# A change to a kernel

A Trainium2 kernel in Tile. Each change is traced through the code before it is run; then its result is given, and at the end why.

## The reference

~~~python
import numpy as np
import jax
import jax.numpy as jnp
def _softmax(x, axis=-1):
    return jax.nn.softmax(x, axis=axis)
def _gelu(x):
    return jax.nn.gelu(x, approximate=True)
def _silu(x):
    return jax.nn.silu(x)
def _sigmoid(x):
    return jax.nn.sigmoid(x)
def _layernorm(x, axis=-1, eps=1e-05):
    m = jnp.mean(x, axis=axis, keepdims=True)
    v = jnp.var(x, axis=axis, keepdims=True)
    return (x - m) / jnp.sqrt(v + eps)
def _scatter_add(tgt, idx, src, axis=0):
    return tgt.at[idx].add(src)
def _segment_sum(src, seg, n):
    return jax.ops.segment_sum(src, seg, n)
kernel_name = 'mk_prb_d1_jaxref_r2_d10c29'
def setup_inputs(seed: int=0):
    np.random.seed(seed)
    _w = jnp.asarray
    def _L0_attn_setup():
        import jax, jax.numpy as jnp
        import numpy as np
        B, S, D, H = (4, 1024, 512, 16)
        HD = D // H
        key = jax.random.key(seed)
        ks = jax.random.split(key, 5)
        s = 1.0 / np.sqrt(D)
        return {'x': jax.random.normal(ks[0], (B, S, D), dtype=jnp.float32), 'W_attn': jax.random.normal(ks[1], (D, 3 * D), dtype=jnp.float32) * s, 'b_attn': jnp.zeros((3 * D,), dtype=jnp.float32), 'W_proj': jax.random.normal(ks[2], (D, D), dtype=jnp.float32) * s, 'b_proj': jnp.zeros((D,), dtype=jnp.float32)}
    _L0_attn_in = _L0_attn_setup()
    def _L0_ffn_setup():
        import jax, jax.numpy as jnp
        import numpy as np
        BLOCK = 16
        _GRID = jnp.array([0.0, 0.5, 1.0, 1.5, 2.0, 3.0, 4.0, 6.0], dtype=jnp.float32)
        _MID = jnp.array([0.25, 0.75, 1.25, 1.75, 2.5, 3.5, 5.0], dtype=jnp.float32)
        def fp4_quant_dequant(x):
            shape = x.shape
            xb = x.reshape(shape[:-1] + (shape[-1] // BLOCK, BLOCK))
            scale = jnp.max(jnp.abs(xb), axis=-1, keepdims=True) / 6.0
            scale = jnp.maximum(scale, jnp.float32(1e-12))
            xn = xb / scale
            idx = jnp.searchsorted(_MID, jnp.abs(xn))
            q = _GRID[idx] * jnp.sign(xn) * scale
            return q.reshape(shape)
        def fp4_linear(x, w):
            xq = fp4_quant_dequant(x)
            wq = fp4_quant_dequant(w)
            return jnp.einsum('bsk,nk->bsn', xq, wq)
        key = jax.random.key(seed)
        k1, k2, k3, k4 = jax.random.split(key, 4)
        H, I = (512, 1408)
        x = jax.random.normal(k1, (4, 2048, H), dtype=jnp.float32)
        w_gate = jax.random.normal(k2, (I, H), dtype=jnp.float32) * 0.02
        w_up = jax.random.normal(k3, (I, H), dtype=jnp.float32) * 0.02
        w_down = jax.random.normal(k4, (H, I), dtype=jnp.float32) * 0.02
        return {'x': x, 'w_gate': w_gate, 'w_up': w_up, 'w_down': w_down}
    _L0_ffn_in = _L0_ffn_setup()
    _d = {'L0_attn_x': _L0_attn_in['x'], 'L0_attn_W_attn': _L0_attn_in['W_attn'], 'L0_attn_b_attn': _L0_attn_in['b_attn'], 'L0_attn_W_proj': _L0_attn_in['W_proj'], 'L0_attn_b_proj': _L0_attn_in['b_proj'], 'L0_ffn_w_gate': _L0_ffn_in['w_gate'], 'L0_ffn_w_up': _L0_ffn_in['w_up'], 'L0_ffn_w_down': _L0_ffn_in['w_down']}
    _x0 = _d['L0_attn_x']
    _d['L0_attn_x'] = jax.random.normal(jax.random.fold_in(jax.random.key(seed), 1), (8, 1024, 512), dtype=_x0.dtype)
    del _x0
    return _d
def reference(L0_attn_x, L0_attn_W_attn, L0_attn_b_attn, L0_attn_W_proj, L0_attn_b_proj, L0_ffn_w_gate, L0_ffn_w_up, L0_ffn_w_down):
    def _L0_attn_ref(x, W_attn, b_attn, W_proj, b_proj):
        import jax, jax.numpy as jnp
        import numpy as np
        B, S, D, H = (4, 1024, 512, 16)
        HD = D // H
        Bx, Sx, Dx = x.shape
        qkv = x @ W_attn + b_attn
        q, k, v = jnp.split(qkv, 3, axis=-1)
        q = q.reshape(Bx, Sx, H, HD).transpose(0, 2, 1, 3)
        k = k.reshape(Bx, Sx, H, HD).transpose(0, 2, 1, 3)
        v = v.reshape(Bx, Sx, H, HD).transpose(0, 2, 1, 3)
        att = jnp.einsum('bhqd,bhkd->bhqk', q, k) * HD ** (-0.5)
        causal = jnp.tril(jnp.ones((Sx, Sx), dtype=bool))
        att = jnp.where(causal[None, None], att, -jnp.inf)
        att = jax.nn.softmax(att, axis=-1)
        y = jnp.einsum('bhqk,bhkd->bhqd', att, v)
        y = y.transpose(0, 2, 1, 3).reshape(Bx, Sx, Dx)
        return y @ W_proj + b_proj
    def _L0_ffn_ref(x, w_gate, w_up, w_down):
        import jax, jax.numpy as jnp
        import numpy as np
        BLOCK = 16
        _GRID = jnp.array([0.0, 0.5, 1.0, 1.5, 2.0, 3.0, 4.0, 6.0], dtype=jnp.float32)
        _MID = jnp.array([0.25, 0.75, 1.25, 1.75, 2.5, 3.5, 5.0], dtype=jnp.float32)
        def fp4_quant_dequant(x):
            shape = x.shape
            xb = x.reshape(shape[:-1] + (shape[-1] // BLOCK, BLOCK))
            scale = jnp.max(jnp.abs(xb), axis=-1, keepdims=True) / 6.0
            scale = jnp.maximum(scale, jnp.float32(1e-12))
            xn = xb / scale
            idx = jnp.searchsorted(_MID, jnp.abs(xn))
            q = _GRID[idx] * jnp.sign(xn) * scale
            return q.reshape(shape)
        def fp4_linear(x, w):
            xq = fp4_quant_dequant(x)
            wq = fp4_quant_dequant(w)
            return jnp.einsum('bsk,nk->bsn', xq, wq)
        gate = fp4_linear(x, w_gate)
        y = fp4_linear(x, w_up)
        h = jax.nn.silu(gate) * y
        return fp4_linear(h, w_down)
    x = L0_attn_x
    xn = _layernorm(x, axis=-1)
    x = x + _L0_attn_ref(xn, L0_attn_W_attn, L0_attn_b_attn, L0_attn_W_proj, L0_attn_b_proj) + _L0_ffn_ref(xn, L0_ffn_w_gate, L0_ffn_w_up, L0_ffn_w_down)
    return x
_drawn_inputs = setup_inputs
def setup_inputs(seed=0):
    import zlib
    import numpy as np
    out = dict(_drawn_inputs(seed))
    spreads = {'L0_attn_b_attn': (0.0, 0.1), 'L0_attn_b_proj': (0.0, 0.1)}
    factors = {}
    for name, (base, spread) in spreads.items():
        noise = np.random.default_rng([zlib.crc32(name.encode()), seed]).standard_normal(out[name].shape)
        drawn = base * np.exp(spread * noise) if base else spread * noise
        out[name] = jnp.asarray(drawn.astype(out[name].dtype))
    for name, factor in factors.items():
        out[name] = (out[name] * factor).astype(out[name].dtype)
    return out
~~~

## The kernel

This version passes the check below. Lines that stand in the diff are not repeated here, as marked.

~~~python
import itertools
from contextlib import ExitStack
import concourse.bass as bass
import concourse.tile as tile
from concourse import mybir
from concourse.masks import make_causal_mask, make_identity
from concourse._compat import with_exitstack
F32 = mybir.dt.float32
F32R = mybir.dt.float32r
BF16 = mybir.dt.bfloat16
I32 = mybir.dt.int32
AF = mybir.ActivationFunctionType
ALU = mybir.AluOpType
AX = mybir.AxisListType
PSUM = bass.MemoryType.PSUM
DRAM = bass.MemoryType.DRAM
P = 128
HEADS = 16
BLOCK = 16
EPS = 1e-5
MASKED = -1e30
@with_exitstack
def kernel_body(
    ctx: ExitStack,
    tc: tile.TileContext,
    x: bass.AP,
    w_attn: bass.AP,
    b_attn: bass.AP,
    w_proj: bass.AP,
    b_proj: bass.AP,
    w_gate: bass.AP,
    w_up: bass.AP,
    w_down: bass.AP,
    out: bass.AP,
):
    nc = tc.nc
    B, S, D = x.shape
    I = w_gate.shape[0]
    HD = D // HEADS
    NC = D // P
    NI = I // P
    NT = S // P
    QT = 2
    QW = QT * P
    HPC = P // HD
    HU = 2
    NU = HEADS // HU
    assert NU == NT
    QG = 4
    W = QG * P
    VW = HD + 1
    AHEAD = 10
    LAG = 5
    SCALE = HD**-0.5
    CW = 4 * P
    chunks = [(c, min(CW, I - c)) for c in range(0, I, CW)]
    const = ctx.enter_context(tc.tile_pool(name="const", bufs=1))
    p1 = ctx.enter_context(tc.tile_pool(name="p1", bufs=1))
    p2 = ctx.enter_context(tc.tile_pool(name="p2", bufs=2))
    p3 = ctx.enter_context(tc.tile_pool(name="p3", bufs=3))
    p4 = ctx.enter_context(tc.tile_pool(name="p4", bufs=4))
    p5 = ctx.enter_context(tc.tile_pool(name="p5", bufs=5))
    p8 = ctx.enter_context(tc.tile_pool(name="p8", bufs=8))
    dram = ctx.enter_context(tc.tile_pool(name="dram", bufs=3, space=DRAM))
    ps_g = ctx.enter_context(tc.tile_pool(name="ps_g", bufs=6, space=PSUM))
    ps_a = ctx.enter_context(tc.tile_pool(name="ps_a", bufs=1, space=PSUM))
    ident = const.tile([P, P], F32, name="ident")
    make_identity(nc, ident)
    mask = const.tile([P, P], F32, name="mask")
    make_causal_mask(nc, mask, mask_val=MASKED)
    power = const.tile([P, 1], F32, name="power")
    nc.gpsimd.memset(power, -0.5)
    pick_f = p1.tile([P, HPC, P], F32, name="full")
    pick = const.tile([P, HPC, P], F32R, name="pick")
    nc.gpsimd.memset(pick_f, 0.0)
# ... lines 76 to 89 stand in the diff
    wgT = const.tile([P, NC, I], F32, name="wgT")
    wuT = const.tile([P, NC, I], F32, name="wuT")
# ... lines 92 to 101 stand in the diff
        nc.sync.dma_start(out=bv, in_=b_attn[2 * D : 3 * D].rearrange("(c p) -> p c", p=P))
        nc.sync.dma_start(out=bp, in_=b_proj.partition_broadcast(P))
# ... lines 104 to 110 stand in the diff
            cols = slice(half * 2 * P, (half + 1) * 2 * P)
            nc.vector.tensor_tensor(bp[:, cols], pb, bp[:, cols], ALU.add)
    def quantised(src, w, xs):
        nb = w // BLOCK
        blocks = lambda a: a.rearrange("p (n e) -> p n e", e=BLOCK)
        spread = lambda a: a.unsqueeze(2).broadcast_to([P, nb, BLOCK])
        scale = p4.tile([P, CW // BLOCK], F32, name="scale")[:, :nb]
        inv = p4.tile([P, CW // BLOCK], F32, name="inv")[:, :nb]
        nc.vector.tensor_reduce(scale, blocks(src), AX.X, ALU.max, apply_absolute_value=True)
        nc.vector.tensor_scalar(scale, scale, 1.0 / 6.0, 1e-12, ALU.mult, ALU.max)
        nc.vector.reciprocal(inv, scale)
        nc.vector.tensor_scalar_mul(inv, inv, 1.0 - 2.0**-24)
        step = p2.tile([P, CW], F32, name="step")[:, :w]
        nc.vector.tensor_tensor(blocks(xs), blocks(src), spread(inv), ALU.mult)
        nc.vector.tensor_scalar(
            step.bitcast(I32), xs.bitcast(I32), 0x7F800000, None, ALU.bitwise_and
        )
        nc.vector.tensor_scalar(step, step, 1.0, 1.5 * 2.0**22, ALU.max, ALU.mult)
        nc.vector.tensor_tensor(xs, xs, step, ALU.add)
        nc.vector.tensor_tensor(xs, xs, step, ALU.subtract)
        nc.vector.tensor_tensor(blocks(xs), blocks(xs), spread(scale), ALU.mult)
        return xs
    def transposed(dst, src, n, engine):
        pt = ps_g.tile([P, 512], F32, name="g")
# ... lines 135 to 156 stand in the diff
        nc.vector.bn_stats(stats, xt)
        nc.vector.bn_aggr(mv, stats)
        nc.vector.tensor_scalar_add(rstd, mv[:, 1:2], EPS)
        nc.gpsimd.tensor_tensor(rstd, rstd, power, ALU.pow)
        nc.vector.tensor_scalar(xt, xt, mv[:, 0:1], rstd, ALU.subtract, ALU.mult)
        return xt
    def prepare(tl, ahead=True):
        i = tl.t % QT
        xn = normed(tl)
        xq = quantised(xn, D, p1.tile([P, CW], F32, name="xs")) if ahead else None
        yield 0.0
        if i == 0:
            tl.batch.xnT = p1.tile([P, NC, QW], F32, name="xnT")
        transposed(tl.batch.xnT[:, :, i * P : (i + 1) * P], xn, NC, nc.scalar.copy)
        yield 0.5
        if ahead:
            yield from keep_quantised(tl, xq)
# ... lines 174 to 194 stand in the diff
                        nc.tensor.matmul(
                            pq[:, j, :],
                            lhsT=wa[:, c, j * P : (j + 1) * P],
                            rhs=xnT[:, c, :],
# ... lines 199 to 204 stand in the diff
                        full[:, j, :],
                        pq[:, j, :],
                        AF.Identity,
                        bias=bqk[:, s, f + j : f + j + 1],
                        scale=SCALE if s == 0 else 1.0,
                    )
                high = p1.tile([P, 2, QW], F32R, name="high")
# ... lines 212 to 225 stand in the diff
                    nc.tensor.matmul(
                        pv[:, i, :],
                        lhsT=xnT[:, c, i * P : (i + 1) * P],
                        rhs=wa[:, c, :],
# ... lines 230 to 262 stand in the diff
        NK = NT * HU
        neg = p2.tile([P, NK], F32, name="neg")
        more = p2.tile([P, NK // 2], F32, name="more")
        for t in range(NT):
            Q, i = t // QG, t % QG
            for r in range(HU):
                k = t * HU + r
                for h in range(Q + 1):
                    n = W if h < Q else (i + 1) * P
                    sc = ps_g.tile([P, W], F32, name="g")
                    nc.tensor.matmul(
                        sc[:, :n],
                        lhsT=un.qs[Q][:, r, i * P : (i + 1) * P],
                        rhs=un.ks[h][:, r, :n],
                        start=True,
                        stop=True,
                    )
                    if h == Q:
                        nc.vector.tensor_tensor(sc[:, n - P : n], sc[:, n - P : n], mask, ALU.add)
                    dst = neg[:, k : k + 1] if h == 0 else more[:, k - NK // 2 : k - NK // 2 + 1]
                    nc.vector.tensor_reduce(dst, sc[:, :n], AX.X, ALU.max, negate=True)
                    yield n * 0.00044
        nc.vector.tensor_tensor(neg[:, NK // 2 :], neg[:, NK // 2 :], more, ALU.min)
        high = p2.tile([P, NK], F32R, name="neg_high")
        nc.vector.tensor_copy(high, neg)
        sh = shifts[un.n % 2]
        parts = sh.rearrange("p i (q r e) -> p q i r e", q=2, e=HD)
        as_parts = lambda a: a.rearrange("p (q i r) -> p q i r", q=2, r=HU)
        for q in range(2):
            nc.vector.tensor_copy(parts[:, q, :, :, 0], as_parts(high.bitcast(F32))[:, q])
            nc.vector.tensor_tensor(
                parts[:, q, :, :, 1], as_parts(neg)[:, q], as_parts(high.bitcast(F32))[:, q], ALU.subtract
            )
        yield 0.6
        pt = ps_g.tile([P, W], F32, name="g")
        for i in range(QG):
            nc.tensor.transpose(pt[:, i * P : (i + 1) * P], sh[:, i, :], ident)
        un.shT = p2.tile([P, W], F32R, name="shT")
        nc.scalar.copy(un.shT, pt)
        yield 0.5
    def weigh(un):
        f, r0 = un.u * HU // HPC, un.u * HU % HPC
        for Q in range(2):
            y = ps_a.tile([P, W], F32, name="y")
            last = (Q + 1) * QG - 1
            waiting = []
            def weighted():
                spent = 0.35
                for j, r, pr, q0 in waiting:
                    h, jj = j // QG, j % QG
                    nc.tensor.matmul(
                        y[r * 2 * HD : r * 2 * HD + VW, q0:],
                        lhsT=un.vs[h][:, jj, r, :],
                        rhs=pr[:, q0:],
                        start=(j == 0),
                        stop=(j == last),
                        skip_group_check=True,
                    )
                    spent += (W - q0) * 0.00088
                return spent
            for j in range(last + 1):
                h, jj = j // QG, j % QG
                q0 = jj * P if h == Q else 0
                fresh = []
                for r in range(HU):
                    w = ps_g.tile([P, W], F32, name="g")
                    nc.tensor.matmul(
                        w[:, q0:], lhsT=pick[:, Q * HU + r, :], rhs=un.shT[:, q0:], start=True, stop=False
                    )
                    nc.tensor.matmul(
                        w[:, q0:],
                        lhsT=un.ks[h][:, r, jj * P : (jj + 1) * P],
                        rhs=un.qs[Q][:, r, q0:],
                        start=False,
                        stop=True,
                    )
                    pr = p8.tile([P, W], F32, name="pr")
                    nc.scalar.activation(pr[:, q0:], w[:, q0:], AF.Exp)
                    if h == Q:
                        nc.gpsimd.affine_select(
                            out=pr[:, q0 : q0 + P],
                            in_=pr[:, q0 : q0 + P],
                            compare_op=ALU.is_ge,
                            fill=0.0,
                            base=0,
                            pattern=[[1, P]],
                            channel_multiplier=-1,
                        )
                    fresh.append((j, r, pr, q0))
                yield (W - q0) * 0.00044 * 4
                if j % 2 == 1 and waiting:
                    yield weighted()
                    waiting = []
                waiting += fresh
            yield weighted()
# ... lines 358 to 379 stand in the diff
            transposed(job.hqT[:, : job.w // P, :], job.hq, job.w // P, nc.scalar.copy)
            yield 0.5
        def down(job):
# ... lines 383 to 402 stand in the diff
            for c in range(NC):
                nc.tensor.matmul(
                    job.g[:, : job.w],
                    lhsT=job.tl.xqT[:, c, :],
                    rhs=wT[:, c, job.i0 : job.i0 + job.w],
# ... lines 408 to 426 stand in the diff
        older = []
        while True:
            pair = [job for job in (next(stream, None), next(stream, None)) if job is not None]
            if not pair and not older:
                return
            for job in pair:
                yield from product(job, wgT)
            for job in pair:
                gated(job)
            if older:
                yield from down(older[0])
            for k, job in enumerate(pair):
                yield from product(job, wuT)
                hidden(job)
                if k == 0 and older[1:]:
                    yield from turn(older[1])
            if older[1:]:
                if not pair:
                    yield from turn(older[1])
                yield from down(older[1])
            if pair:
                yield 0.5
                yield from turn(pair[0])
# ... lines 450 to 456 stand in the diff
            nc.sync.dma_start(
                out=inv[r * HD : (r + 1) * HD],
                in_=tl.batch.inverses.rearrange("u h t -> (u h) t")
# ... lines 460 to 478 stand in the diff
            self.v = dram.tile([NT, P, HEADS, VW], F32, name="v_kept")
            self.y = dram.tile([NC, P, S], F32, name="y_kept")
            self.sums = dram.tile([NU, HU, S], F32, name="sums_kept")
            self.inverses = dram.tile([NU, HU, S], F32, name="inv_kept")
    class Job:
        def __init__(self, tl, i0, w):
            self.tl, self.i0, self.w = tl, i0, w
    class Tile:
        def __init__(self, n):
            self.n, self.b, self.t = n, n // NT, n % NT
    class Unit:
        def __init__(self, n):
# ... lines 491 to 504 stand in the diff
        spent = 0.0
        while spent < total:
            try:
                cost = next(step)
            except StopIteration:
                return
            spent += cost
            yield cost
    N = B * NT
    tiles = [Tile(n) for n in range(N)]
    units = [Unit(n) for n in range(N)]
    batches = []
    def begin(n, ahead=True):
        tl = tiles[n]
        if tl.t == 0:
# ... lines 520 to 566 stand in the diff
    "L0_attn_b_attn",
    "L0_attn_W_proj",
    "L0_attn_b_proj",
    "L0_ffn_w_gate",
    "L0_ffn_w_up",
    "L0_ffn_w_down",
]
_OUTS = [((8, 1024, 512), "float32")]
def kernel(**inputs):
    import numpy as _np
    import concourse.bacc as _bacc
    import concourse.tile as _tile
    from concourse import mybir as _mybir
    from concourse.bass_utils import run_bass_kernel_spmd as _run
    nc = _bacc.Bacc("TRN2", target_bir_lowering=False, num_devices=1)
    arrays, args = {}, []
    for name in _INS:
        a = _np.ascontiguousarray(inputs[name])
        arrays[f"in_{name}_dram"] = a
        args.append(nc.dram_tensor(f"in_{name}_dram", a.shape, _mybir.dt.from_np(a.dtype), kind="ExternalInput").ap())
    for i, (shape, dtype) in enumerate(_OUTS):
        dt = _mybir.dt.from_np(_np.dtype(dtype))
        args.append(nc.dram_tensor(f"out_{i}_dram", shape, dt, kind="ExternalOutput").ap())
    with _tile.TileContext(nc) as tc:
        kernel_body(tc, *args)
    r = _run(nc, [arrays], core_ids=[0])
    got = tuple(r.results[0][f"out_{i}_dram"] for i in range(len(_OUTS)))
    return got[0]
~~~

## The check

Each version is built for the chip and then run in the instruction-level simulator with its race detector on. The run must end, and the outputs must be finite and agree with the reference within bounds. A version can fail by a data race, a semaphore race, a deadlock, NaN or inf, wrong values, a read of memory that it has not written, or a refusal by the build. The simulator fills memory that was never written with NaN and refuses most reads of bytes that still belong to an earlier tile. Tile gives a tile its slot at its first write; tiles of one tag take their slots in the order in which the code first writes them, while other ready work may be reordered; a deadlock over slots is found when the kernel is built.

## Change 1, to the kernel above

~~~diff
--- before.py
+++ after.py
@@ -76,14 +76,13 @@
     for k in range(HPC):
         nc.gpsimd.memset(pick_f[k * HD : (k + 1) * HD, k, :], 1.0)
     nc.vector.tensor_copy(pick, pick_f)
-    shifts, v_outs = [], []
+    shifts = []
     for k in range(2):
         sh = const.tile([P, QG, P], F32, name=f"shift{k}")
         nc.gpsimd.memset(sh, 0.0)
         shifts.append(sh)
-        v = const.tile([P, QT, HEADS // 2, VW], F32, name=f"v{k}")
-        nc.gpsimd.memset(v, 1.0)
-        v_outs.append(v)
+    v_out = const.tile([P, QT, HEADS // 2, VW], F32, name="v")
+    nc.gpsimd.memset(v_out, 1.0)
     bqk = const.tile([P, 2, NC], F32, name="bqk")
     bv = const.tile([P, NC], F32, name="bv")
     bp = const.tile([P, D], F32, name="bp")
@@ -92,10 +91,35 @@
     wdT = const.tile([P, NI, D], F32, name="wdT")
     wa_in = w_attn.rearrange("(c p) f -> p c f", p=P)
     wp_in = w_proj.rearrange("(c p) f -> p c f", p=P)
-    def weights(src, col):
-        wa = p2.tile([P, NC, 2 * P], F32, name="wa")
-        nc.sync.dma_start(out=wa, in_=src[:, :, col : col + 2 * P])
-        return wa
+    clock = [0.0]
+    waiting_list = []
+    class Later:
+        def __init__(self, us, action):
+            self.due, self.action = clock[0] + us, action
+            waiting_list.append(self)
+        def now(self):
+            if self.action is not None:
+                action, self.action = self.action, None
+                action()
+    def passed(us):
+        clock[0] += us
+        for entry in [e for e in waiting_list if e.due <= clock[0]]:
+            waiting_list.remove(entry)
+            entry.now()
+    class Ring:
+        def __init__(self, pool, name, src):
+            self.pool, self.name, self.src = pool, name, src
+            self.cols = itertools.cycle(range(0, src.shape[2], 2 * P))
+            self.loaded = []
+        def load(self):
+            col = next(self.cols)
+            w = self.pool.tile([P, NC, 2 * P], F32, name=self.name)
+            nc.sync.dma_start(out=w, in_=self.src[:, :, col : col + 2 * P])
+            self.loaded.append(w)
+        def take(self):
+            return self.loaded.pop(0)
+    ring_a = Ring(p2, "wa", wa_in)
+    ring_p = Ring(p1, "wp", wp_in)
     def load_biases():
         nc.sync.dma_start(out=bqk, in_=b_attn[0 : 2 * D].rearrange("(s c p) -> p s c", p=P, c=NC))
         nc.vector.tensor_scalar_mul(bqk[:, 0, :], bqk[:, 0, :], SCALE)
@@ -104,7 +128,8 @@
         wide = p1.tile([P, NC, P], F32, name="xqT")
         nc.vector.tensor_copy(wide, bv.unsqueeze(2).broadcast_to([P, NC, P]))
         for half in range(2):
-            wp = weights(wp_in, half * 2 * P)
+            ring_p.load()
+            wp = ring_p.take()
             pb = ps_g.tile([P, 2 * P], F32, name="g")
             for c in range(NC):
                 nc.tensor.matmul(pb, lhsT=wide[:, c, :], rhs=wp[:, c, :], start=(c == 0), stop=(c == NC - 1))
@@ -135,22 +160,35 @@
         for i in range(n):
             nc.tensor.transpose(pt[:, i * P : (i + 1) * P], src[:, i * P : (i + 1) * P], ident)
         engine(dst, pt[:, : n * P].rearrange("p (n e) -> p n e", e=P))
-    def quantise_weight(src, dst):
-        rows, cols = src.shape
-        for r in range(rows // P):
-            for c in range(0, cols, CW):
-                w = min(CW, cols - c)
-                raw = p3.tile([P, CW], F32, name="hid")[:, :w]
-                nc.sync.dma_start(out=raw, in_=src[r * P : (r + 1) * P, c : c + w])
-                wq = quantised(raw, w, raw)
-                transposed(
-                    dst[:, c // P : (c + w) // P, r * P : (r + 1) * P], wq, w // P, nc.scalar.copy
-                )
-                yield 0.5
+    def weights_quantised():
+        pieces = []
+        for src, dst in ((w_gate, wgT), (w_up, wuT), (w_down, wdT)):
+            rows, cols = src.shape
+            for r in range(0, rows, P):
+                for c in range(0, cols, CW):
+                    pieces.append((src, dst, r, c, min(CW, cols - c)))
+        def load(src, dst, r, c, w):
+            raw = p3.tile([P, CW], F32, name="hid")[:, :w]
+            nc.sync.dma_start(out=raw, in_=src[r : r + P, c : c + w])
+            return raw
+        loaded = [load(*piece) for piece in pieces[:2]]
+        done = []
+        for k, piece in enumerate(pieces):
+            if k + 2 < len(pieces):
+                loaded.append(load(*pieces[k + 2]))
+            raw = loaded.pop(0)
+            done.append((piece, quantised(raw, piece[4], raw)))
+            yield 0.0
+            if k > 0 or k == len(pieces) - 1:
+                for (_, dst, r, c, w), wq in done[: 2 if k == len(pieces) - 1 else 1]:
+                    transposed(dst[:, c // P : (c + w) // P, r : r + P], wq, w // P, nc.scalar.copy)
+                done.pop(0)
+            yield 0.5
+    def load_tokens(tl):
+        tl.xt = p2.tile([P, D], F32, name="xt")
+        nc.sync.dma_start(out=tl.xt, in_=x[tl.b, tl.t * P : (tl.t + 1) * P, :])
     def normed(tl):
-        b, t = tl.b, tl.t
-        xt = p2.tile([P, D], F32, name="xt")
-        nc.sync.dma_start(out=xt, in_=x[b, t * P : (t + 1) * P, :])
+        xt = tl.xt
         stats = p4.tile([P, 6], F32, name="stats")
         mv = p4.tile([P, 2], F32, name="mv")
         rstd = p4.tile([P, 1], F32, name="rstd")
@@ -174,21 +212,29 @@
         if i == QT - 1:
             yield from project(tl.batch, tl.t // QT)
     def prepare_late(tl):
+        load_tokens(tl)
+        yield 0.1
         xn = normed(tl)
         xq = quantised(xn, D, xn)
         yield 1.0
         yield from keep_quantised(tl, xq)
+    kept = []
+    stored = []
+    def settle(entries):
+        while entries:
+            entries.pop().now()
     def keep_quantised(tl, xq):
+        settle(kept)
         xqT = p1.tile([P, NC, P], F32, name="xqT")
         transposed(xqT, xq, NC, nc.scalar.copy)
         tl.xq = dram.tile([P, NC, P], F32, name="xq_kept", bufs=AHEAD + LAG + 4)
-        nc.sync.dma_start(out=tl.xq, in_=xqT)
+        kept.append(Later(2.0, lambda: nc.sync.dma_start(out=tl.xq, in_=xqT)))
         yield 0.5
     def project(batch, g):
         xnT = batch.xnT
         for s in range(2):
             for f in range(0, NC, 2):
-                wa = weights(wa_in, s * D + f * P)
+                wa = ring_a.take()
                 pq = ps_g.tile([P, 2, QW], F32, name="g")
                 for j in range(2):
                     for c in range(NC):
@@ -199,6 +245,8 @@
                             start=(c == 0),
                             stop=(c == NC - 1),
                         )
+                ring_a.load()
+                settle(stored)
                 full = p1.tile([P, 2, QW], F32, name="full")
                 for j in range(2):
                     nc.scalar.activation(
@@ -212,14 +260,16 @@
                 low = p1.tile([P, 2, QW], F32R, name="low")
                 nc.vector.tensor_copy(high, full)
                 nc.vector.tensor_tensor(low, full, high.bitcast(F32), ALU.subtract)
-                for piece, part in ((0, high), (1, low)):
-                    nc.sync.dma_start(
-                        out=batch.qk[s, piece, f : f + 2, :, g * QW : (g + 1) * QW].rearrange("f p t -> p f t"),
-                        in_=part.bitcast(F32),
-                    )
+                def store(s=s, f=f, high=high, low=low):
+                    for piece, part in ((0, high), (1, low)):
+                        nc.sync.dma_start(
+                            out=batch.qk[s, piece, f : f + 2, :, g * QW : (g + 1) * QW].rearrange("f p t -> p f t"),
+                            in_=part.bitcast(F32),
+                        )
+                stored.append(Later(4.0, store))
                 yield 3.4
         for f in range(0, NC, 2):
-            wa = weights(wa_in, 2 * D + f * P)
+            wa = ring_a.take()
             pv = ps_g.tile([P, QT, 2 * P], F32, name="g")
             for i in range(QT):
                 for c in range(NC):
@@ -230,33 +280,34 @@
                         start=(c == 0),
                         stop=(c == NC - 1),
                     )
-            v = v_outs[f // 2]
-            nc.scalar.copy(v[:, :, :, :HD], pv.rearrange("p i (h d) -> p i h d", d=HD))
-            h0 = f * HPC
-            nc.sync.dma_start(
-                out=batch.v[g * QT : (g + 1) * QT, :, h0 : h0 + HEADS // 2, :].rearrange("t p h e -> p t h e"),
-                in_=v,
-            )
+            ring_a.load()
+            settle(stored)
+            nc.scalar.copy(v_out[:, :, :, :HD], pv.rearrange("p i (h d) -> p i h d", d=HD))
+            def store(h0=f * HPC):
+                nc.sync.dma_start(
+                    out=batch.v[g * QT : (g + 1) * QT, :, h0 : h0 + HEADS // 2, :].rearrange("t p h e -> p t h e"),
+                    in_=v_out,
+                )
+            stored.append(Later(3.0, store))
             yield 3.4
-    def load_unit(un):
-        b, u = un.b, un.u
-        f, r0 = u * HU // HPC, u * HU % HPC
+    def load_half(un, h):
+        f, r0 = un.u * HU // HPC, un.u * HU % HPC
         for name, s, pieces, lst in (("qs", 0, (0, 0, 1, 1), un.qs), ("ks", 1, (0, 1, 0, 1), un.ks)):
-            for h in range(2):
-                tl = p5.tile([P, HU, W], F32R, name=name)
-                for g, piece in enumerate(pieces):
-                    nc.sync.dma_start(
-                        out=tl.bitcast(F32)[g * HD : (g + 1) * HD],
-                        in_=un.batch.qk[s, piece, f, r0 * HD : (r0 + HU) * HD, h * W : (h + 1) * W].rearrange(
-                            "(r d) t -> d r t", d=HD
-                        ),
-                    )
-                lst.append(tl)
+            tl = p5.tile([P, HU, W], F32R, name=name)
+            for g, piece in enumerate(pieces):
+                nc.sync.dma_start(
+                    out=tl.bitcast(F32)[g * HD : (g + 1) * HD],
+                    in_=un.batch.qk[s, piece, f, r0 * HD : (r0 + HU) * HD, h * W : (h + 1) * W].rearrange(
+                        "(r d) t -> d r t", d=HD
+                    ),
+                )
+            lst.append(tl)
+    def load_values(un):
         for h in range(2):
             v = p4.tile([P, QG, HU, VW], F32, name="vs")
             nc.sync.dma_start(
                 out=v,
-                in_=un.batch.v[h * QG : (h + 1) * QG, :, u * HU : (u + 1) * HU, :].rearrange("t p h e -> p t h e"),
+                in_=un.batch.v[h * QG : (h + 1) * QG, :, un.u * HU : (un.u + 1) * HU, :].rearrange("t p h e -> p t h e"),
             )
             un.vs.append(v)
     def maxima(un):
@@ -358,22 +409,28 @@
             yu = p2.tile([P, W], F32, name="yu")
             for r in range(HU):
                 nc.scalar.copy(yu[r * 2 * HD : r * 2 * HD + VW, :], y[r * 2 * HD : r * 2 * HD + VW, :])
-            for r in range(HU):
-                rows = (r0 + r) * HD
-                nc.sync.dma_start(
-                    out=un.batch.y[f, rows : rows + HD, Q * W : (Q + 1) * W], in_=yu[r * 2 * HD : r * 2 * HD + HD, :]
-                )
-                nc.sync.dma_start(
-                    out=un.batch.sums[un.u, r : r + 1, Q * W : (Q + 1) * W],
-                    in_=yu[r * 2 * HD + HD : r * 2 * HD + VW, :],
-                )
+            def store(Q=Q, yu=yu):
+                for r in range(HU):
+                    rows = (r0 + r) * HD
+                    nc.sync.dma_start(
+                        out=un.batch.y[f, rows : rows + HD, Q * W : (Q + 1) * W],
+                        in_=yu[r * 2 * HD : r * 2 * HD + HD, :],
+                    )
+                    nc.sync.dma_start(
+                        out=un.batch.sums[un.u, r : r + 1, Q * W : (Q + 1) * W],
+                        in_=yu[r * 2 * HD + HD : r * 2 * HD + VW, :],
+                    )
+                if Q == 1:
+                    Later(8.0, invert)
+            Later(4.0, store)
             yield 0.0
-        flat = HU * S // P
-        over = lambda a: a.rearrange("r (p e) -> (r p) e", e=flat)
-        z = p2.tile([P, flat], F32, name="z")
-        nc.sync.dma_start(out=z, in_=over(un.batch.sums[un.u]))
-        nc.vector.reciprocal(z, z)
-        nc.sync.dma_start(out=over(un.batch.inverses[un.u]), in_=z)
+        def invert():
+            flat = HU * S // P
+            over = lambda a: a.rearrange("r (p e) -> (r p) e", e=flat)
+            z = p2.tile([P, flat], F32, name="z")
+            nc.sync.dma_start(out=z, in_=over(un.batch.sums[un.u]))
+            nc.vector.reciprocal(z, z)
+            Later(8.0, lambda: nc.sync.dma_start(out=over(un.batch.inverses[un.u]), in_=z))
     def network(tiles):
         def turn(job):
             job.hqT = p2.tile([P, CW // P, P], F32, name="hqT")
@@ -383,20 +440,21 @@
             tl = job.tl
             if job.i0 == 0:
                 tl.acc = ps_a.tile([P, D], F32, name="acc")
+                tl.xr = p3.tile([P, D], F32, name="res")
+                nc.sync.dma_start(out=tl.xr, in_=x[tl.b, tl.t * P : (tl.t + 1) * P, :])
+                nc.gpsimd.tensor_tensor(tl.xr, tl.xr, bp, ALU.add)
             for j in range(job.w // P):
                 i = job.i0 // P + j
                 nc.tensor.matmul(
                     tl.acc, lhsT=job.hqT[:, j, :], rhs=wdT[:, i, :], start=(i == 0), stop=(i == NI - 1)
                 )
-                if j % 2 == 1:
-                    yield 1.7
+                if j % 2 == 1 or j == job.w // P - 1:
+                    yield 0.86 * (j % 2 + 1)
             if i == NI - 1:
-                xr = p3.tile([P, D], F32, name="res")
-                nc.sync.dma_start(out=xr, in_=x[tl.b, tl.t * P : (tl.t + 1) * P, :])
-                nc.gpsimd.tensor_tensor(xr, xr, bp, ALU.add)
+                xr = tl.xr
                 nc.vector.tensor_tensor(xr, tl.acc, xr, ALU.add)
                 tl.part = dram.tile([P, D], F32, name="part_kept", bufs=NT + 6)
-                nc.sync.dma_start(out=tl.part, in_=xr)
+                Later(4.0, lambda: nc.sync.dma_start(out=tl.part, in_=xr))
             yield 0.1
         def product(job, wT):
             job.g = ps_g.tile([P, CW], F32, name="g")
@@ -408,19 +466,22 @@
                     start=(c == 0),
                     stop=(c == NC - 1),
                 )
-                if c == 1:
-                    yield 1.7
-            yield 1.7
+                if c % 2 == 1:
+                    yield 1.7 * job.w / CW
         def gated(job):
             job.hid = p3.tile([P, CW], F32, name="hid")[:, : job.w]
             nc.scalar.activation(job.hid, job.g[:, : job.w], AF.Silu)
         def hidden(job):
             nc.vector.tensor_tensor(job.hid, job.hid, job.g[:, : job.w], ALU.mult)
             job.hq = quantised(job.hid, job.w, job.hid)
+        def load(tl):
+            tl.xqT = p3.tile([P, NC, P], F32, name="xqT_in")
+            nc.sync.dma_start(out=tl.xqT, in_=tl.xq)
         def jobs():
-            for tl in tiles:
-                tl.xqT = p3.tile([P, NC, P], F32, name="xqT_in")
-                nc.sync.dma_start(out=tl.xqT, in_=tl.xq)
+            load(tiles[0])
+            for tl, following in zip(tiles, tiles[1:] + [None]):
+                if following is not None:
+                    Later(4.0, lambda following=following: load(following))
                 for i0, w in chunks:
                     yield Job(tl, i0, w)
         stream = jobs()
@@ -450,7 +511,7 @@
             older = pair
     def finish(tl):
         t = tl.t
-        yT = p2.tile([P, NC, P], F32, name="yT")
+        yT = p1.tile([P, NC, P], F32, name="yT")
         nc.sync.dma_start(out=yT, in_=tl.batch.y[:, :, t * P : (t + 1) * P].rearrange("f p t -> p f t"))
         inv = p1.tile([P, NC, P], F32, name="inv_y")
         for r in range(HPC):
@@ -460,19 +521,20 @@
                 .rearrange("(f r) t -> r f t", r=HPC)[r, :, t * P : (t + 1) * P]
                 .partition_broadcast(HD),
             )
-        part = p3.tile([P, D], F32, name="res")
-        nc.sync.dma_start(out=part, in_=tl.part)
         nc.vector.tensor_tensor(yT, yT, inv, ALU.mult)
-        yield 0.0
+        yield 0.3
         po = ps_g.tile([P, D], F32, name="g")
         for half in range(2):
             cols = slice(half * 2 * P, (half + 1) * 2 * P)
-            wp = weights(wp_in, half * 2 * P)
+            wp = ring_p.take()
             for c in range(NC):
                 nc.tensor.matmul(po[:, cols], lhsT=yT[:, c, :], rhs=wp[:, c, :], start=(c == 0), stop=(c == NC - 1))
+            ring_p.load()
+            yield 1.7
+        part = p3.tile([P, D], F32, name="res")
+        nc.sync.dma_start(out=part, in_=tl.part)
         nc.vector.tensor_tensor(part, po, part, ALU.add)
-        nc.sync.dma_start(out=out[tl.b, t * P : (t + 1) * P, :], in_=part)
-        yield 3.4
+        Later(6.0, lambda: nc.sync.dma_start(out=out[tl.b, t * P : (t + 1) * P, :], in_=part))
     class Batch:
         def __init__(self):
             self.qk = dram.tile([2, 2, NC, P, S], F32, name="qk_kept")
@@ -491,14 +553,16 @@
             self.n, self.b, self.u = n, n // NU, n % NU
             self.qs, self.ks, self.vs = [], [], []
     def run(step):
-        for _ in step:
-            pass
+        for cost in step:
+            passed(cost)
     def merge(streams):
         live = [[0.0, total, step] for step, total in streams]
         while live:
             s = min(live, key=lambda s: s[0] / s[1])
             try:
-                s[0] += next(s[2])
+                cost = next(s[2])
+                s[0] += cost
+                passed(cost)
             except StopIteration:
                 live.remove(s)
     def up_to(step, total):
@@ -520,47 +584,71 @@
             batches.append(Batch())
         tl.batch = batches[tl.b]
         return prepare(tl, ahead)
-    def weights_quantised():
-        for src, dst in ((w_gate, wgT), (w_up, wuT), (w_down, wdT)):
-            yield from quantise_weight(src, dst)
-    with tc.manual_schedule(engines={mybir.EngineType.PE, mybir.EngineType.Activation}):
+    with tc.manual_schedule(
+        engines={mybir.EngineType.PE, mybir.EngineType.Activation, mybir.EngineType.SP}
+    ):
+        for n in range(2):
+            load_tokens(tiles[n])
+        ring_a.load()
+        ring_a.load()
         load_biases()
-        for n in range(AHEAD):
-            run(begin(n, n >= NT))
+        ring_p.load()
+        def prologue():
+            for n in range(AHEAD):
+                if n >= 2:
+                    load_tokens(tiles[n])
+                yield from begin(n, n >= NT)
+        PIECES = sum((w.shape[0] // P) * -(-w.shape[1] // CW) for w in (w_gate, w_up, w_down))
+        EARLY = PIECES // 2
+        weights_steps = weights_quantised()
+        merge([(prologue(), 10.7 * AHEAD), (up_to(weights_steps, EARLY * 0.5), EARLY * 0.5)])
         for un in units:
             un.batch = None
-        PIECES = sum((w.shape[0] // P) * -(-w.shape[1] // CW) for w in (w_gate, w_up, w_down))
-        weights_steps = weights_quantised()
         net = network(tiles)
-        TILE = sum(2 * 3.4 * w / CW + 0.6 + w / P * 0.86 for _, w in chunks)
-        for n in range(2):
+        TILE = sum(2 * 3.4 * w / CW + w / P * 0.86 + 0.85 for _, w in chunks)
+        for n in range(3):
             units[n].batch = batches[0]
-            load_unit(units[n])
+        for n, h in ((0, 0), (0, 1), (1, 0)):
+            load_half(units[n], h)
+        load_values(units[0])
         run(maxima(units[0]))
         for n in range(N):
             streams = []
             if n + 2 < N:
                 units[n + 2].batch = batches[units[n + 2].b]
-                load_unit(units[n + 2])
+            def loads(n=n):
+                if n + 1 < N:
+                    load_half(units[n + 1], 1)
+                if n + 2 < N:
+                    load_half(units[n + 2], 0)
+                if n + 1 < N:
+                    load_values(units[n + 1])
+            Later(1.0, loads)
             if n + AHEAD < N:
+                load_tokens(tiles[n + AHEAD])
                 streams.append((begin(n + AHEAD), 21.5 if n % QT == QT - 1 else 1.0))
             if n >= NT + 1:
-                streams.append((finish(tiles[n - NT - 1]), 3.4))
+                streams.append((finish(tiles[n - NT - 1]), 3.7))
             streams.append((weigh(units[n]), 19.0))
             if n >= LAG:
                 streams.append((up_to(net, TILE), TILE))
             else:
-                part = PIECES / LAG * 0.5
-                streams.append((up_to(weights_steps, part), part))
+                part = (PIECES - EARLY) / LAG * 0.5
+                streams.append((up_to(weights_steps, part + 0.01), part))
                 for tl in tiles[n * NT // LAG : (n + 1) * NT // LAG]:
                     streams.append((prepare_late(tl), 1.5))
             if n + 1 < N:
                 streams.append((maxima(units[n + 1]), 6.5))
             merge(streams)
-        aside = [finish(tiles[n]) for n in range(N - NT - 1, N - LAG)]
-        merge([(net, LAG * TILE), (itertools.chain(*aside), 3.4 * len(aside))])
+        left = [finish(tiles[n]) for n in range(N - NT - 1, N)]
         for n in range(N - LAG, N):
-            run(finish(tiles[n]))
+            count = 1 if n in (N - LAG, N - 1) else 2
+            some, left = left[:count], left[count:]
+            merge([(up_to(net, TILE), TILE), (itertools.chain(*some), 3.7 * count)])
+        run(net)
+        for step in left:
+            run(step)
+        passed(100.0)
 _INS = [
     "L0_attn_x",
     "L0_attn_W_attn",
~~~

### Trace

1. Hunks in order.
- Consts: `v_outs` (two tiles) becomes one `v_out`.
- `weights` is replaced by `Later`, `passed` and two `Ring`s: tag "wa" (2 slots) and a new tag "wp" (1 slot).
- `load_biases` uses `ring_p`.
- `weights_quantised` loads two pieces ahead in tag "hid" (3 slots) and transposes one piece late.
- `load_tokens` is split from `normed` ("xt", 2 slots).
- Stores of xq, q/k, v, y, sums, inverses, part and out are delayed.
- `load_unit` becomes `load_half` and `load_values`.
- `down` loads "res" early; `network` loads "xqT_in" of the following tile ahead; "yT" goes to one slot; `finish` holds `po` over yields.
- The driver puts SP in the manual schedule and merges the streams anew.

2. Space. "wp" adds 4·256·4 = 4096 B per partition. Dropped: one v tile, 2·8·33·4 = 2112 B, and one yT slot, 2048 B. The net is −64 B. New operands use only DMA, DVE, Pool and ACT forms already legal on SBUF; `tl.xr` with `bp` on Pool touches no PSUM.

3. Rings. `ring_a` columns cycle 0, 256, ..., 1280, six per `project`, taken in the order q, q, k, k, v, v. That equals the old `s * D + f * P` and `2 * D + f * P`. Each load follows the matmuls of the tile taken, so SP waits only on PE work already traced. `ring_p`: the bias loop consumes 0 and 256, and the later load is 0 again; `finish` takes 0, loads 256, takes 256, loads 0. Only one `finish` is alive at a time because they are chained.

4. "hid" has three slots. At k=1, pieces 0, 1 and 2 hold them and `load(*pieces[3])` is traced before piece 0 is transposed. Can SP hang here? The load waits on the transpose of piece 0 on PE, traced after `yield 0.0`. A zero cost leaves this stream's ratio unchanged, so `merge` picks it again; no other SP work that PE needs comes between. PE reaches the transpose, the slot frees, and SP continues. The same holds at k=16/17, where `up_to` stops only after a 0.5 yield. PIECES = 11+11+12 = 34, EARLY = 17, and then each stage takes four pieces (part 1.7+0.01 gives 2.0), so all are done by n=4. The last k transposes two entries.

5. "xt" at n=1 has tile 11, late 1 and late 2 on two slots. `begin` is first in the list and runs through its zero yield to its transpose before the others start, so the last read of tile 11's xt is traced before the late loads. This closes.

6. Single-slot sources of delayed stores. xqT: `settle(kept)` precedes the next write. high/low and `v_out`: `settle(stored)` precedes the next write. The lambdas capture generator-local or default-bound values. The last v store is due after 3.0 and is followed by `yield 3.4`, so it is traced before any unit of that batch is loaded.

7. Does `store` with Q == 1 call `invert` before its `def` runs? The total of `weigh` is 19.02 against 19.0. After the copies `yield 0.0` keeps the stream minimal, so it resumes at once and defines `invert` before 4.0 can pass.

8. q/k loads. Iteration n loads (n+1, half 1) and (n+2, half 0) 1.0 in. Live: 2+2+1 = 5 slots. `maxima` reaches half 1 after 1.13 of its own cost, so the lists are filled. vs: 2+2 = 4 slots. Unit 8b half 0 is loaded at n=8b−2, and the batch's last projection is at n=8b−3.

9. y, sums, inverses: delays 4+8+8 = 20. For the last batch, unit 63 ends in the last main iteration, and one epilogue stage (about 34 of clock) separates it from `finish` of tile 56. Earlier batches have a whole iteration between.

10. "res", three slots, loaded by SP. If all three were held with their stores traced later on SP, the load would be a deadlock. The xr store is 4.0 late; from the last `down` of a tile to the first `down` of the next lie at least 0.1+3.4+0.5+2.55 = 6.55, so it is out before the next xr. A part store is 6.0 late; with two finishes per stage the parts are about 19 apart, only after the last of these stages closer, and the third tile back has always been stored.

11. tl.part must be stored before `finish` reads it. After the very last `down` only 0.1 passes, and `finish(tile 63)` adds 3.7: together 3.8 < 4.0. Does net end that late? The nominal sum is exactly 64·TILE with TILE = 30.71. Each `up_to` overshoots to a step boundary. With positions measured from the second pair, modulo the 61.42 period: 17.66, 48.62, 19.38, 50.34, 19.98, 52.14, 22.18, 53.84, ..., and after call 28 it is 9.39 in the next period, against nominal 46.82. The lead is 24.0 and never shrinks. In the last stage net therefore ends at a ratio of about 0.22 or earlier, and tile 62's finish passes about 1.7 more. With 0.1 and 3.7 that is above 4.0. Tiles 60 to 62 also have their downs done, since the pipeline lag of about 13 is less than the lead.

12. xqT_in: the load of the following tile is 4.0 after the draw of the current tile's first job, and a pair costs about 20. Three are live at most. xq of tile 7 is stored within iteration 4; net starts at 5.

13. PSUM "g": two job.g and one `po` are held over yields, leaving three slots for the tiles that release promptly; `po`'s reader depends on nothing in those beyond order. acc stays single and in order. Epilogue counts 1+2+2+2+1 = 8, plus one left, make 9 finishes; `passed(100.0)` flushes the out stores.

14. Weighing. No unordered access, missing store or cycle was found. The riskiest access is `nc.sync.dma_start(out=part, in_=tl.part)` for the last tile, closed by the accumulated overshoot from `while spent < total`; next is the fourth "hid" load, closed by `yield 0.0`. The remaining risk is slot handling under SP's manual order. The forecast is a pass.

Verdict before the run: it passes the check (chance of passing: 83 in 100).

### Result

The version passed the check. It also gave the right result on a Trainium2 chip.

## Why change 1 passed

A near version produced NaN or inf:

~~~text
NonfiniteError: inv_kept_26336 has 4096 nan elements, 25%
~~~

From that version to this one:

~~~diff
--- before.py
+++ after.py
@@ -643,5 +643,5 @@
         left = [finish(tiles[n]) for n in range(N - NT - 1, N)]
         for n in range(N - LAG, N):
-            count = max(1, len(left) - LAG)
+            count = 1 if n in (N - LAG, N - 1) else 2
             some, left = left[:count], left[count:]
             merge([(up_to(net, TILE), TILE), (itertools.chain(*some), 3.7 * count)])
~~~

The place that the near version broke is the epilogue's read of `inverses`. Unit 63 is weighed in the last main iteration. Its inverse reaches DRAM only after `Later(4.0, store)`, `Later(8.0, invert)` and a further `Later(8.0, ...)`: at least 20 of clock. The finishes of tiles 56 to 63 all read it.

`count = 1 if n in (N - LAG, N - 1) else 2` puts only tile 55, of the previous batch, into the first epilogue stage. That stage passes about 30.7 + 3.7 = 34.4, so the store is traced before the finish of tile 56.

The near version has `max(1, len(left) - LAG)` = 9 − 5 = 4, so tiles 55 to 58 share the first stage with the network. Tile 56 then starts at a quarter of the stage, at about 45.5 / 4 = 11.4 of clock, before 20.

The message fits exactly. For each `r` the read covers 4 · 32 · 128 = 16384 elements. Only f = 3 of unit 63 (heads 14 and 15, r = 2 and 3) is missing: 32 · 128 = 4096, or 25%.

The deciding rule comes from the code and the stated check: `Later` delays the tracing of a write, a read traced earlier cannot depend on it, and unwritten memory is NaN.

The trace in hindsight. Step 9 decided it: it added 4+8+8 = 20 and set it against one stage of about 34. Step 13's counts 1+2+2+2+1, plus one left, agree with the code. Recounted and right: 19.02 in step 7, 1.13 in step 8, 6.55 in step 10, and 30.71 with the first position 17.66 in step 11. The later positions up to call 28 were not recounted one by one; they are consistent with the lead of 24.0. Step 14 named the last `tl.part` read as riskiest; the near run shows that the inverses were the place a small edit broke. The pass settles its doubt about slots under SP's manual order for this version.

To carry over. When stores are deferred by a trace-time clock, add up the whole chain of delays and compare it with the clock passed before the first reader, above all in the epilogue, where streams are regrouped.
